# A change to a kernel

A Trainium2 kernel in raw Bass. Each change is traced through the code before it is run; then its result is given, and at the end why.

## The inputs

The reference program's inputs, by name, type and shape:

~~~text
r_dense_features: float32 [512, 128]
ids: int32 [512, 26]
tbl_0: float32 [1250, 128]
tbl_1: float32 [1000, 128]
tbl_2: float32 [1250, 128]
tbl_3: float32 [1250, 128]
tbl_4: float32 [12500, 128]
tbl_5: float32 [1250, 128]
tbl_6: float32 [125000, 128]
tbl_7: float32 [1000, 128]
tbl_8: float32 [12500, 128]
tbl_9: float32 [1250, 128]
tbl_10: float32 [1250, 128]
tbl_11: float32 [1250, 128]
tbl_12: float32 [12500, 128]
tbl_13: float32 [1000, 128]
tbl_14: float32 [12500, 128]
tbl_15: float32 [12500, 128]
tbl_16: float32 [1000, 128]
tbl_17: float32 [12500, 128]
tbl_18: float32 [1250, 128]
tbl_19: float32 [1000, 128]
tbl_20: float32 [1250, 128]
tbl_21: float32 [1000, 128]
tbl_22: float32 [12500, 128]
tbl_23: float32 [1000, 128]
tbl_24: float32 [1250, 128]
tbl_25: float32 [1000, 128]
W_top1: float32 [607, 512]
b_top1: float32 [512]
W_top2: float32 [512, 256]
b_top2: float32 [256]
W_top3: float32 [256, 1]
~~~

## The kernel

This version passes the check below.

~~~python
from contextlib import ExitStack
import numpy as np
import concourse.bass as bass
from concourse import mybir
F32 = mybir.dt.float32
F32R = mybir.dt.float32r
I32 = mybir.dt.int32
ALU = mybir.AluOpType
ACT = mybir.ActivationFunctionType
TABLES = 26
FEATURES = TABLES + 1
SLOTS = 32
COLUMNS = 14
PAIR_PARTS = 4
HOT = (0, 2, 1, 7, 13, 16, 19, 21, 23, 25)
HOT_PARTS = (10, 10, 8, 8, 8, 8, 8, 8, 8, 8)
STEPS = ((0, 8, 2), (0, 0, 8), (1, 8, 2), (1, 0, 8)) + tuple((n, 0, 8) for n in range(2, len(HOT)))
STEP_PARTS = 8
GATHERED = tuple(i for i in range(TABLES) if i not in HOT)
UNIT, BLOCK = 32, 64
TOGETHER = 4
GROUPS = len(GATHERED) // TOGETHER
UNITS_PER_TILE = 4
GATHERS = UNITS_PER_TILE * GROUPS
RING = 4
TURN_EARLY = {5 + u: u for u in range(7)}
EARLY = len(TURN_EARLY)
WARM = (4, 4, 4, 2)
FEATURE_OF = (0, *(1 + i for i in HOT), *(1 + i for i in GATHERED))
def pair_places():
    for k in range(4):
        for g in range(SLOTS):
            for i in range(PAIR_PARTS):
                c = 4 * i + k
                if g >= FEATURES or c >= COLUMNS:
                    yield 32 * k + g, i, None, False
                elif c + 1 <= g <= c + 13:
                    yield 32 * k + g, i, (c, g), False
                elif c + COLUMNS < FEATURES and g != c + COLUMNS:
                    yield 32 * k + g, i, (min(g, c + COLUMNS), max(g, c + COLUMNS)), True
                else:
                    yield 32 * k + g, i, None, False
FREE_ROWS = ((27, 5, 0, 4), (59, 5, 0, 4), (91, 5, 0, 3), (123, 3, 0, 3), (64, 64, 3, 1))
def dense_places():
    return [(p, i) for row, rows, part, parts in FREE_ROWS for p in range(row, row + rows) for i in range(part, part + parts)]
def pieces():
    whole = [(n * BLOCK, BLOCK) for n in range(7)]
    return whole + [(7 * BLOCK, UNIT), (7 * BLOCK + UNIT, UNIT)]
PIECES = pieces()
def pieces_through(sample):
    return sum(first + count <= sample for first, count in PIECES)
def dlrm_program(nc, ids, gathered_tables, hot_ids, hot_tables, dense_t, w_pairs, w_again, w2, columns, late_rows, y):
    dim, batch = dense_t.shape
    P = 128
    tiles, units, blocks = batch // P, batch // UNIT, batch // BLOCK
    tile_blocks, quads = P // BLOCK, BLOCK // 4
    hidden1, hidden2 = w_pairs.shape[2], w2.shape[1]
    n1, n2 = hidden1 // P, hidden2 // P
    n_hot = len(HOT)
    table_ring, ids_ring = 3, 4
    n_steps = len(STEPS)
    hot_list = [(n, c) for n, (of, first, count) in enumerate(STEPS) for c in range(count)]
    act_share = [i for i, (n, c) in enumerate(hot_list) if c == 5]
    assert GROUPS == 4 and len(GATHERED) % TOGETHER == 0 and hidden1 == 512 and 1 + n_hot + len(GATHERED) == FEATURES
    with ExitStack() as ctx:
        def sbuf(name, shape, dt=F32):
            return ctx.enter_context(nc.sbuf_tensor(name, shape, dt))
        def psum(name, shape):
            return ctx.enter_context(nc.psum_tensor(name, shape, F32))
        def sem(name):
            return ctx.enter_context(nc.semaphore(name))
        ids_sb = sbuf("ids_sb", [P, tiles + 1, GATHERS], I32)
        row_at = sbuf("row_at", [P, tiles, GATHERS], I32)
        rows = sbuf("rows", [P, units, GROUPS, dim])
        whole_t = sbuf("whole_t", [P, 1 + n_hot, batch])
        features_t = sbuf("features_t", [P, RING * BLOCK, SLOTS])
        pairs = sbuf("pairs", [P, 2, 2, PAIR_PARTS, P])
        late_sb = sbuf("late_sb", [P, PAIR_PARTS], I32)
        w_pairs_sb = sbuf("w_pairs_sb", [P, PAIR_PARTS, hidden1])
        w_again_sb = sbuf("w_again_sb", [P, PAIR_PARTS, hidden1])
        w2_sb = sbuf("w2_sb", [P, n1, hidden2])
        columns_sb = sbuf("columns_sb", [P, n1 + n2 + n2])
        b1_sb, b2_sb, w3_sb = columns_sb[:, 0:n1], columns_sb[:, n1:n1 + n2], columns_sb[:, n1 + n2:n1 + 2 * n2]
        hidden1_t = sbuf("hidden1_t", [P, n1, P])
        hidden2_t = sbuf("hidden2_t", [P, 2, n2, P])
        y_row = sbuf("y_row", [1, batch])
        ident = sbuf("ident", [P, P])
        row_ids = sbuf("row_ids", [P, 2, max(HOT_PARTS)])
        hot_ids_sb = sbuf("hot_ids_sb", [P, ids_ring, batch], I32)
        table_sb = sbuf("table_sb", [P, table_ring, STEP_PARTS * dim])
        table_hi = sbuf("table_hi", [P, 3, STEP_PARTS * dim], F32R)
        table_lo = sbuf("table_lo", [P, 3, STEP_PARTS * dim], F32R)
        distance = sbuf("distance", [P, 2, batch])
        one_hot = sbuf("one_hot", [P, 2, STEP_PARTS, batch], F32R)
        turn_ps = psum("turn_ps", [P, 2, 512])
        gram_ps = psum("gram_ps", [P, 2, quads, 2 * SLOTS])
        layer1_ps = psum("layer1_ps", [P, 512])
        layer2_ps = psum("layer2_ps", [P, 512])
        ids_in, dense_in, rows_found = sem("ids_in"), sem("dense_in"), sem("rows_found")
        hot_ids_in = [sem(f"hot_ids_in{n}") for n in range(n_hot)]
        hot_in = [sem(f"hot_in{n}") for n in range(n_steps)]
        weights_in, pair_weights_in = sem("weights_in"), sem("pair_weights_in")
        w_summed, start_zeroed = sem("w_summed"), sem("start_zeroed")
        w_banked = sem("w_banked")
        ident_zeroed, ident_made, row_ids_made = sem("ident_zeroed"), sem("ident_made"), sem("row_ids_made")
        hi_made, hi_banked, lo_made, distance_made = sem("hi_made"), sem("hi_banked"), sem("lo_made"), sem("distance_made")
        one_hot_dve, one_hot_act = sem("one_hot_dve"), sem("one_hot_act")
        step_used, whole_made = sem("step_used"), sem("whole_made")
        dense_joined = [sem(f"dense_joined{t}") for t in range(tiles)]
        rows_in = [sem(f"rows_in{u}") for u in range(units)]
        first_ids_in = sem("first_ids_in")
        last_rows_in = sem("last_rows_in")
        turned, placed = sem("turned"), sem("placed")
        whole_placed, first_placed = sem("whole_placed"), sem("first_placed")
        gram_done, pairs_act, pairs_dve, folded = sem("gram_done"), sem("pairs_act"), sem("pairs_dve"), sem("folded")
        layer1_done, layer1_out = sem("layer1_done"), sem("layer1_out")
        layer2_done, layer2_out, layer2_out_dve = sem("layer2_done"), sem("layer2_out"), sem("layer2_out_dve")
        layer3_done, y_out, y_stored = sem("layer3_done"), sem("y_out"), sem("y_stored")
        n_pair_loads, n_other_loads = 2, 3
        slots = features_t[:, :, :].rearrange("p b s -> p s b")
        first_gathered = 1 + n_hot
        def ring_at(n):
            return n % RING * BLOCK
        flat_features = features_t[:, :, :].rearrange("p b s -> p (b s)")
        def turned_at(u):
            return turn_ps[:, u % 2, :]
        def unit_columns(u):
            at = ring_at(u // 2) + u % 2 * UNIT
            return features_t[:, at:at + UNIT, first_gathered:FEATURES]
        def turned_unit(u):
            return turned_at(u).rearrange("p (b s) -> p b s", s=TOGETHER * GROUPS)
        last_turned = turned_at(units)[:, 0:UNIT * TOGETHER].rearrange("p (b s) -> p b s", s=TOGETHER)
        def pair_block(n, j, k):
            count = len(range(k, COLUMNS, 4))
            first, size = PIECES[n]
            b, nq = first % P + j, size // 4
            at = 2 * COLUMNS * (j % 2)
            src = gram_ps[32 * j:32 * j + FEATURES, n % 2, 0:nq, at:at + 2 * COLUMNS].rearrange("p q (h c) -> p q h c", h=2)
            src = src[:, :, :, k:k + 4 * (count - 1) + 1:4].rearrange("p q h i -> p h i q")
            return pairs[32 * k:32 * k + FEATURES, first // P % 2, :, 0:count, b:b + 4 * (nq - 1) + 1:4], src
        def quadrants_of_act(n):
            return (0,) if n == 7 else (0, 1)
        def hot_bank(n):
            return gram_ps[:, (n + n_hot) % 2, 0:quads // 2, :].rearrange("p q c -> p (q c)")
        banks = [layer1_ps[:, :], layer2_ps[:, :], gram_ps[:, 0, quads // 2:, :].rearrange("p q c -> p (q c)")]
        weight_banks = [layer1_ps[:, :], layer2_ps[:, :]]
        banked = [(n, c, min(count - c, 4)) for n, (of, first, count) in enumerate(STEPS) for c in range(0, count, 4)]
        def banked_before(n):
            return len([at for at in banked if at[0] < n])
        def columns_of(c, count):
            return slice(c * dim, (c + count) * dim)
        def row_id(n, c):
            of, first, count = STEPS[n]
            return row_ids[:, int(HOT_PARTS[of] != STEP_PARTS), first + c:first + c + 1]
        def last_of_table(n):
            return n + 1 == n_steps or STEPS[n + 1][0] != STEPS[n][0]
        def one_hot_at(i):
            n, c = hot_list[i]
            return one_hot[:, n % 2, c, :]
        def parts_made(n, of_act):
            return len([i for i, (m, c) in enumerate(hot_list) if m < n and (i in act_share) == of_act])
        layer1_at = [layer1_ps[:, m * P:(m + 1) * P] for m in range(n1)]
        layer2_at = [layer2_ps[:, m * P:(m + 1) * P] for m in range(n2)]
        layer3_at = layer2_ps[0:1, n2 * P:(n2 + 1) * P]
        spare = [gram_ps[:, n, h * (quads // 2):h * (quads // 2) + 2, :].rearrange("p q c -> p (q c)")
                 for n in range(2) for h in range(2)]
        last_layer1_at = [layer1_ps[:, 0:P], turn_ps[:, 0, 0:P], turn_ps[:, 1, 0:P], spare[3]]
        last_layer2_at = [spare[1], spare[2]]
        last_layer3_at = spare[0][0:1, :]
        def table_of(n):
            of, first, count = STEPS[n]
            at = (sum(HOT_PARTS[:of]) + first) * dim
            return hot_tables[:, at:at + count * dim]
        y_line = y.rearrange("(o b) c -> o (b c)", o=1)
        with nc.Block() as block:
            @block.sync
            def _(sp):
                sp.dma_start(ids_sb[:, 0:2, :], ids[:, 0:2, :]).then_inc(first_ids_in, 16)
                for n, (of, first, count) in enumerate(STEPS):
                    if of != STEPS[n - 1][0] or n == 0:
                        if of >= ids_ring:
                            sp.wait_ge(one_hot_dve, parts_made(n - ids_ring + 1, False))
                            sp.wait_ge(one_hot_act, parts_made(n - ids_ring + 1, True))
                        sp.dma_start(hot_ids_sb[:, of % ids_ring, :], hot_ids[of:of + 1, :].broadcast_to([P, batch])).then_inc(hot_ids_in[of], 16)
                    if n >= table_ring:
                        sp.wait_ge(lo_made, banked_before(n - table_ring + 1))
                    if n >= 2:
                        sp.dma_start(table_sb[:, n % table_ring, 0:count * dim], table_of(n)).then_inc(hot_in[n], 16)
                    if n == 1:
                        sp.dma_start(ids_sb[:, 2:, :], ids[:, 2:, :]).then_inc(ids_in, 16)
                    if n == 2:
                        sp.dma_start(whole_t[:, 0, :], dense_t).then_inc(dense_in, 16)
                sp.dma_start(w_pairs_sb[:, :, :], w_pairs).then_inc(pair_weights_in, 16)
                sp.dma_start(w_again_sb[:, :, :], w_again).then_inc(pair_weights_in, 16)
                sp.dma_start(w2_sb[:, :, :], w2.rearrange("(c p) n -> p c n", p=P)).then_inc(weights_in, 16)
                def join_dense(t):
                    at = 0
                    for row, rows, part, parts in FREE_ROWS:
                        sp.dma_start(pairs[row:row + rows, t % 2, 0, part:part + parts, :],
                                     dense_t[at:at + rows * parts, t * P:(t + 1) * P].rearrange("(r i) b -> r i b", i=parts)
                                     ).then_inc(dense_joined[t], 16)
                        at += rows * parts
                sp.wait_ge(start_zeroed, 2)
                join_dense(0)
                join_dense(1)
                for t in range(tiles - 2):
                    sp.wait_ge(layer1_done, (t + 1) * n1)
                    join_dense(t + 2)
                    sp.wait_ge(y_out, t + 1)
                    sp.dma_start(y_line[:, t * P:(t + 1) * P], y_row[0:1, t * P:(t + 1) * P]).then_inc(y_stored, 16)
                sp.wait_ge(y_out, tiles)
                sp.dma_start(y_line[:, (tiles - 2) * P:], y_row[0:1, (tiles - 2) * P:]).then_inc(y_stored, 16)
                sp.wait_ge(y_stored, 16 * (tiles - 1))
            @block.gpsimd
            def _(pool):
                nc.gpsimd.memset(ident[:, :], 0.0).then_inc(ident_zeroed, 1)
                for kind, parts in enumerate((STEP_PARTS, max(HOT_PARTS))):
                    nc.gpsimd.iota(row_ids[:, kind, 0:parts], pattern=[[1, parts]], base=0, channel_multiplier=parts,
                                   allow_small_or_imprecise_dtypes=True).then_inc(row_ids_made, 1)
                pool.wait_ge(ident_zeroed, 1)
                nc.gpsimd.affine_select(out=ident[:, :], in_=ident[:, :], compare_op=ALU.not_equal, fill=1.0,
                                        base=0, pattern=[[-1, P]], channel_multiplier=1).then_inc(ident_made, 1)
                for t in range(tiles):
                    pool.wait_ge(rows_found, 1 + min(t, 1))
                    for h in range(UNITS_PER_TILE):
                        for m in range(GROUPS):
                            at = h * GROUPS + m
                            pool.indirect_dma_start(rows[:, UNITS_PER_TILE * t + h, m, :], None, gathered_tables,
                                                    bass.IndirectOffsetOnAxis(ap=row_at[:, t, at:at + 1], axis=0)
                                                    ).then_inc(last_rows_in if t == tiles - 1 and at == GATHERS - 1
                                                               else rows_in[UNITS_PER_TILE * t + h], 16)
            @block.scalar
            def _(act):
                act.dma_start(table_sb[:, 0, 0:STEPS[0][2] * dim], table_of(0)).then_inc(hot_in[0], 16)
                act.dma_start(table_sb[:, 1, :], table_of(1)).then_inc(hot_in[1], 16)
                act.dma_start(columns_sb[:, :], columns).then_inc(weights_in, 16)
                act.dma_start(late_sb[:, :], late_rows).then_inc(weights_in, 16)
                def place_unit(u):
                    if u // 2 >= RING:
                        act.wait_ge(gram_done, u // 2 - RING + 1)
                    if u >= EARLY:
                        act.wait_ge(turned, u - EARLY + 1)
                    else:
                        act.wait_ge(step_used, [n for n, early in TURN_EARLY.items() if early == u][0] + 1)
                    act.copy(unit_columns(u), turned_unit(u)).then_inc(placed, 1)
                def place_last_unit():
                    u, most = units - 1, TOGETHER * (GROUPS - 1)
                    act.wait_ge(gram_done, u // 2 - RING + 1)
                    act.wait_ge(turned, u - EARLY + 1)
                    act.copy(unit_columns(u)[:, :, 0:most], turned_unit(u)[:, :, 0:most]).then_inc(placed, 1)
                    act.wait_ge(turned, u - EARLY + 2)
                    act.copy(unit_columns(u)[:, :, most:], last_turned).then_inc(placed, 1)
                def act_part(n):
                    at = [hot_list[i][0] for i in act_share].index(n)
                    return at, act_share[at]
                def distance_part(n):
                    of = STEPS[n][0]
                    at, i = act_part(n)
                    act.wait_ge(hot_ids_in[of], 16)
                    if at >= 2:
                        act.wait_ge(one_hot_act, at - 1)
                    nc.scalar.activation(distance[:, at % 2, :], hot_ids_sb[:, of % ids_ring, :], ACT.Abs, scale=-1.0,
                                         bias=row_id(*hot_list[i])).then_inc(distance_made, 1)
                def one_hot_part(n):
                    at, i = act_part(n)
                    if n >= 2:
                        act.wait_ge(step_used, n - 1)
                    act.wait_ge(distance_made, at + 1)
                    nc.scalar.activation(one_hot_at(i), distance[:, at % 2, :], ACT.Relu, scale=-1.0,
                                         bias=1.0).then_inc(one_hot_act, 1)
                def high_part(n):
                    act.wait_ge(hot_in[n], 16)
                    if n >= 3:
                        act.wait_ge(step_used, n - 2)
                    own = columns_of(0, STEPS[n][2])
                    nc.scalar.activation(table_hi[:, n % 3, own], table_sb[:, n % table_ring, own], ACT.Copy).then_inc(hi_made, 1)
                def bank_high(n):
                    for at, (step, c, count) in enumerate(banked):
                        if step == n:
                            if at >= 3:
                                act.wait_ge(lo_made, at - 2)
                            act.wait_ge(hi_made, n + 1)
                            nc.scalar.activation(banks[at % 3][:, 0:count * dim], table_hi[:, n % 3, columns_of(c, count)].bitcast(F32),
                                                 ACT.Copy).then_inc(hi_banked, 1)
                def copy_whole(n):
                    of = STEPS[n][0]
                    act.wait_ge(step_used, n + 1)
                    for first, end in ((0, BLOCK), (BLOCK, RING * BLOCK)) if of == n_hot - 1 else ((0, RING * BLOCK),):
                        act.copy(features_t[:, first:end, 1 + of], hot_bank(of)[:, first:end]).then_inc(first_placed, 1)
                    nc.scalar.activation(whole_t[:, 1 + of, RING * BLOCK:], hot_bank(of)[:, RING * BLOCK:], ACT.Copy).then_inc(whole_made, 1)
                def bank_weights(parts):
                    act.wait_ge(pair_weights_in, 16 * n_pair_loads)
                    for i in parts:
                        if i < 2:
                            act.wait_ge(lo_made, len(banked))
                        else:
                            act.wait_ge(w_summed, i - 1)
                        nc.scalar.activation(weight_banks[i % 2], w_again_sb[:, i, :], ACT.Copy).then_inc(w_banked, 1)
                high_part(0)
                bank_high(0)
                high_part(1)
                bank_high(1)
                act.wait_ge(row_ids_made, 2)
                distance_part(1)
                one_hot_part(1)
                high_part(2)
                bank_high(2)
                high_part(3)
                bank_high(3)
                for n in range(2, n_steps):
                    if STEPS[n][2] == STEP_PARTS:
                        one_hot_part(n)
                    if last_of_table(n - 1):
                        copy_whole(n - 1)
                    if n + 2 < n_steps:
                        high_part(n + 2)
                    if n + 1 < n_steps and STEPS[n + 1][2] == STEP_PARTS:
                        distance_part(n + 1)
                    if n + 2 < n_steps:
                        bank_high(n + 2)
                    if n == n_steps - 1:
                        bank_weights((0, 1))
                    if n - 1 in TURN_EARLY:
                        place_unit(TURN_EARLY[n - 1])
                    if n == n_steps - 1:
                        bank_weights((2, 3))
                copy_whole(n_steps - 1)
                place_unit(TURN_EARLY[n_steps - 1])
                place_unit(7)
                def pairs_of_act(n, quadrants=(0, 1)):
                    act.wait_ge(gram_done, n + 1)
                    for j in quadrants:
                        for k in range(4):
                            last = act.copy(*pair_block(n, j, k))
                    if j == quadrants_of_act(n)[-1]:
                        last.then_inc(pairs_act, 1)
                def layer1_relu(t, at):
                    for m in range(n1):
                        if t < tiles - 1:
                            act.wait_ge(layer1_done, (t + 1) * n1)
                        else:
                            act.wait_ge(layer1_done, t * n1 + m + 1)
                        nc.scalar.activation(hidden1_t[:, m, :], at[m], ACT.Relu, bias=b1_sb[:, m:m + 1]).then_inc(layer1_out, 1)
                def layer2_relu(t, at, parts=range(n2)):
                    act.wait_ge(layer2_done, t + 1)
                    for m in parts:
                        nc.scalar.activation(hidden2_t[:, t % 2, m, :], at[m], ACT.Relu, bias=b2_sb[:, m:m + 1]).then_inc(layer2_out, 1)
                def results(t, at):
                    act.wait_ge(layer3_done, t + 1)
                    nc.scalar.activation(y_row[0:1, t * P:(t + 1) * P], at, ACT.Copy).then_inc(y_out, 1)
                act.wait_ge(weights_in, 16 * n_other_loads)
                pairs_of_act(0)
                pairs_of_act(1)
                place_unit(8)
                pairs_of_act(2)
                place_unit(9)
                layer1_relu(0, layer1_at)
                pairs_of_act(3)
                place_unit(10)
                layer2_relu(0, layer2_at)
                pairs_of_act(4)
                place_unit(11)
                results(0, layer3_at)
                layer1_relu(1, layer1_at)
                pairs_of_act(5, (0,))
                place_unit(12)
                place_unit(13)
                pairs_of_act(5, (1,))
                layer2_relu(1, layer2_at)
                pairs_of_act(6, (0,))
                place_unit(14)
                pairs_of_act(6, (1,))
                results(1, layer3_at)
                pairs_of_act(7, (0,))
                place_last_unit()
                layer1_relu(2, layer1_at)
                pairs_of_act(8)
                layer2_relu(2, layer2_at)
                layer1_relu(tiles - 1, last_layer1_at)
                layer2_relu(tiles - 1, last_layer2_at, range(n2 - 1))
                results(2, layer3_at)
                results(tiles - 1, last_layer3_at)
            @block.vector
            def _(dve):
                nc.vector.memset(features_t[:, :, FEATURES:SLOTS], 0.0).then_inc(start_zeroed, 1)
                dve.wait_ge(first_ids_in, 16)
                nc.vector.tensor_tensor(row_at[:, 0, :], ids_sb[:, 1, :], ids_sb[:, 0, :], ALU.add).then_inc(rows_found, 1)
                nc.vector.memset(pairs[:, :, :, :, :], 0.0).then_inc(start_zeroed, 1)
                dve.wait_ge(ids_in, 16)
                starts = ids_sb[:, 0:1, :].broadcast_to([P, tiles - 1, GATHERS])
                nc.vector.tensor_tensor(row_at[:, 1:, :], ids_sb[:, 2:, :], starts, ALU.add).then_inc(rows_found, 1)
                dve.wait_ge(row_ids_made, 2)
                def place_whole(n):
                    dve.wait_ge(gram_done, n - RING + 1)
                    at = ring_at(n)
                    nc.vector.tensor_copy(slots[:, 0:first_gathered, at:at + BLOCK],
                                          whole_t[:, :, n * BLOCK:(n + 1) * BLOCK]).then_inc(whole_placed, 1)
                def low_pieces(n, pieces):
                    for at in [at for at, (step, c, count) in enumerate(banked) if step == n][pieces]:
                        step, c, count = banked[at]
                        own = columns_of(c, count)
                        dve.wait_ge(hi_banked, at + 1)
                        nc.vector.tensor_tensor(table_lo[:, n % 3, own], table_sb[:, n % table_ring, own],
                                                banks[at % 3][:, 0:count * dim], ALU.subtract).then_inc(lo_made, 1)
                first_piece, second_piece = slice(0, 1), slice(1, None)
                for i, (n, c) in enumerate(hot_list):
                    of = STEPS[n][0]
                    if c == 0:
                        dve.wait_ge(hot_ids_in[of], 16)
                        if n >= 2:
                            dve.wait_ge(step_used, n - 1)
                    if i not in act_share:
                        nc.vector.tensor_scalar(one_hot_at(i), hot_ids_sb[:, of % ids_ring, :], row_id(n, c),
                                                None, ALU.is_equal).then_inc(one_hot_dve, 1)
                    if n == 0 and c == 1:
                        low_pieces(0, first_piece)
                    if n == 1 and c == 4:
                        low_pieces(1, first_piece)
                        low_pieces(1, second_piece)
                    if n + 1 < n_steps and n > 0:
                        if c == (7 if n == 1 else min(2, STEPS[n][2] - 1)):
                            low_pieces(n + 1, first_piece)
                        if c == (7 if n == 1 else min(6, STEPS[n][2] - 1)):
                            low_pieces(n + 1, second_piece)
                dve.wait_ge(dense_in, 16)
                nc.vector.tensor_copy(slots[:, 0, 0:RING * BLOCK], whole_t[:, 0, 0:RING * BLOCK]).then_inc(whole_placed, RING)
                for n in range(PAIR_PARTS):
                    dve.wait_ge(w_banked, n + 1)
                    nc.vector.tensor_tensor(w_pairs_sb[:, n, :], w_pairs_sb[:, n, :], weight_banks[n % 2], ALU.add).then_inc(w_summed, 1)
                dve.wait_ge(whole_made, n_hot)
                def pairs_of_dve(n):
                    dve.wait_ge(gram_done, n + 1)
                    for j in [j for j in range(4) if j not in quadrants_of_act(n)]:
                        for k in range(4):
                            last = nc.vector.tensor_copy(*pair_block(n, j, k))
                    last.then_inc(pairs_dve, 1)
                def fold(n):
                    dve.wait_ge(pairs_act, n + 1)
                    dve.wait_ge(pairs_dve, n + 1)
                    first, size = PIECES[n]
                    dve.wait_ge(dense_joined[first // P], 16 * len(FREE_ROWS))
                    b = first % P
                    both = pairs[:, first // P % 2, :, :, b:b + size]
                    late = late_sb[:, :].rearrange("p (i o) -> p i o", o=1).broadcast_to([P, PAIR_PARTS, size])
                    nc.vector.copy_predicated(both[:, 0], late, both[:, 1]).then_inc(folded, 1)
                dve.wait_ge(weights_in, 16 * n_other_loads)
                pairs_of_dve(0)
                pairs_of_dve(1)
                fold(0)
                fold(1)
                place_whole(4)
                pairs_of_dve(2)
                fold(2)
                pairs_of_dve(3)
                fold(3)
                place_whole(5)
                pairs_of_dve(4)
                fold(4)
                place_whole(6)
                pairs_of_dve(5)
                fold(5)
                place_whole(7)
                pairs_of_dve(6)
                pairs_of_dve(7)
                fold(6)
                fold(7)
                pairs_of_dve(8)
                fold(8)
                dve.wait_ge(layer2_done, tiles)
                nc.vector.tensor_scalar(hidden2_t[:, (tiles - 1) % 2, n2 - 1, :], last_layer2_at[n2 - 1], b2_sb[:, n2 - 1:n2], 0.0,
                                        ALU.add, ALU.max).then_inc(layer2_out_dve, 1)
            @block.tensor
            def _(pe):
                def turn_unit(u):
                    if u >= 2:
                        pe.wait_ge(placed, u - 1)
                    pe.wait_ge(rows_in[u], 16 * GROUPS)
                    for m in range(GROUPS):
                        out = turned_unit(u)[:, :, m * TOGETHER:(m + 1) * TOGETHER].rearrange("p b s -> p s b")
                        last = nc.tensor.transpose(out, rows[:, u, m, :], ident[:, :])
                    if u >= EARLY:
                        last.then_inc(turned, 1)
                def turn_last_unit():
                    u = units - 1
                    pe.wait_ge(placed, u - 1)
                    pe.wait_ge(rows_in[u], 16 * (GROUPS - 1))
                    for m in range(GROUPS - 1):
                        out = turned_unit(u)[:, :, m * TOGETHER:(m + 1) * TOGETHER].rearrange("p b s -> p s b")
                        last = nc.tensor.transpose(out, rows[:, u, m, :], ident[:, :])
                    last.then_inc(turned, 1)
                    pe.wait_ge(placed, u)
                    pe.wait_ge(last_rows_in, 16)
                    nc.tensor.transpose(last_turned.rearrange("p b s -> p s b"), rows[:, u, GROUPS - 1, :], ident[:, :]).then_inc(turned, 1)
                def products(n):
                    first, size = PIECES[n]
                    of = first // BLOCK
                    pe.wait_ge(whole_placed, of + 1)
                    pe.wait_ge(first_placed, n_hot + min(of, 1))
                    pe.wait_ge(placed, (first + size) // UNIT + (first + size == batch))
                    if n < 2:
                        pe.wait_ge(whole_made, n_hot - 1 + n)
                    else:
                        pe.wait_ge(pairs_act, n - 1)
                        pe.wait_ge(pairs_dve, n - 1)
                    for q in range(size // 4):
                        for h in range(2):
                            b = ring_at(of) + first % BLOCK + q * 4 + 2 * h
                            last = nc.tensor.matmul(gram_ps[64 * h:64 * h + SLOTS + FEATURES, n % 2, q, 0:4 * COLUMNS],
                                                    flat_features[:, b * SLOTS:b * SLOTS + SLOTS + FEATURES],
                                                    features_t[:, b:b + 2, 0:2 * COLUMNS], start=True, stop=True)
                    last.then_inc(gram_done, 1)
                def layer1_pairs(t, m, at):
                    pe.wait_ge(folded, pieces_through((t + 1) * P))
                    for i in range(PAIR_PARTS):
                        last = nc.tensor.matmul(at[m], w_pairs_sb[:, i, m * P:(m + 1) * P], pairs[:, t % 2, 0, i, :],
                                                start=(i == 0), stop=(i == PAIR_PARTS - 1))
                    last.then_inc(layer1_done, 1)
                def layer1(t, parts):
                    if t >= 1:
                        pe.wait_ge(layer1_out, t * n1)
                    for m in parts:
                        layer1_pairs(t, m, layer1_at)
                def layer2(t, at, parts=range(n2)):
                    pe.wait_ge(layer1_out, (t + 1) * n1)
                    if t >= 1:
                        pe.wait_ge(y_out, t)
                    for m in parts:
                        for i in range(n1):
                            last = nc.tensor.matmul(at[m], w2_sb[:, i, m * P:(m + 1) * P],
                                                    hidden1_t[:, i, :], start=(i == 0), stop=(i == n1 - 1))
                    if m == n2 - 1:
                        last.then_inc(layer2_done, 1)
                def layer3(t, at, of_act, of_dve):
                    pe.wait_ge(layer2_out, of_act)
                    if of_dve > 0:
                        pe.wait_ge(layer2_out_dve, of_dve)
                    for i in range(n2):
                        last = nc.tensor.matmul(at, w3_sb[:, i:i + 1], hidden2_t[:, t % 2, i, :], start=(i == 0), stop=(i == n2 - 1))
                    last.then_inc(layer3_done, 1)
                pe.wait_ge(ident_made, 1)
                for copies in WARM:
                    idents = ident[:, :].rearrange("p (o c) -> p o c", o=1).broadcast_to([P, copies, P])
                    nc.tensor.matmul(turn_ps[:, 1, 0:copies * P], ident[:, :], idents, start=True, stop=True)
                for i, (n, c) in enumerate(hot_list):
                    of, first, count = STEPS[n]
                    if c == STEP_PARTS - 2 and n in TURN_EARLY:
                        turn_unit(TURN_EARLY[n])
                    if c == 0 and of >= 2:
                        pe.wait_ge(whole_made, of - 1)
                    if c == 0:
                        pe.wait_ge(hi_made, n + 1)
                    if c % 4 == 0:
                        pe.wait_ge(lo_made, banked.index((n, c, min(count - c, 4))) + 1)
                    if i in act_share:
                        pe.wait_ge(one_hot_act, act_share.index(i) + 1)
                    else:
                        pe.wait_ge(one_hot_dve, i + 1 - len([a for a in act_share if a < i]))
                    own = columns_of(c, 1)
                    begins, ends = n == 0 or of != STEPS[n - 1][0], last_of_table(n)
                    nc.tensor.matmul(hot_bank(of), table_hi[:, n % 3, own], one_hot_at(i),
                                     start=(begins and c == 0), stop=False)
                    last = nc.tensor.matmul(hot_bank(of), table_lo[:, n % 3, own], one_hot_at(i),
                                            start=False, stop=(ends and c == count - 1))
                    if c == count - 1:
                        last.then_inc(step_used, 1)
                turn_unit(7)
                products(0)
                products(1)
                turn_unit(8)
                products(2)
                turn_unit(9)
                pe.wait_ge(w_summed, PAIR_PARTS)
                layer1(0, (0, 1, 2, 3))
                products(3)
                turn_unit(10)
                layer2(0, layer2_at)
                products(4)
                layer1(1, (0, 1))
                turn_unit(11)
                layer3(0, layer3_at, n2, 0)
                layer1(1, (2, 3))
                products(5)
                turn_unit(12)
                layer2(1, layer2_at, (0,))
                turn_unit(13)
                layer2(1, layer2_at, (1,))
                products(6)
                turn_unit(14)
                layer3(1, layer3_at, 2 * n2, 0)
                layer1(2, (0,))
                products(7)
                layer1(2, (1, 2))
                turn_last_unit()
                layer1(2, (3,))
                products(8)
                layer2(2, layer2_at)
                for m in range(n1):
                    layer1_pairs(tiles - 1, m, last_layer1_at)
                for i in range(n1):
                    pe.wait_ge(layer1_out, (tiles - 1) * n1 + i + 1)
                    for m in range(n2):
                        last = nc.tensor.matmul(last_layer2_at[m], w2_sb[:, i, m * P:(m + 1) * P],
                                                hidden1_t[:, i, :], start=(i == 0), stop=(i == n1 - 1))
                last.then_inc(layer2_done, 1)
                layer3(2, layer3_at, 3 * n2, 0)
                layer3(tiles - 1, last_layer3_at, tiles * n2 - 1, 1)
def kernel(**inputs):
    import numpy as _np
    import concourse.bacc as _bacc
    from concourse import mybir as _mybir
    from concourse.bass_utils import run_bass_kernel_spmd as _run
    nc = _bacc.Bacc("TRN2", target_bir_lowering=False, num_devices=1)
    arrays = {}
    def give(name, a):
        a = _np.ascontiguousarray(a)
        arrays[f"in_{name}"] = a
        return nc.dram_tensor(f"in_{name}", a.shape, _mybir.dt.from_np(a.dtype), kind="ExternalInput").ap()
    w1 = _np.asarray(inputs["W_top1"])
    dim = inputs["r_dense_features"].shape[1]
    pair_row = {}
    for a in range(FEATURES):
        for b in range(a + 1, FEATURES):
            pair_row[a, b] = dim + len(pair_row)
    w_pairs = _np.zeros((128, PAIR_PARTS, w1.shape[1]), w1.dtype)
    late_rows = _np.zeros((128, PAIR_PARTS), _np.int32)
    for p, i, pair, late in pair_places():
        late_rows[p, i] = late
        if pair is not None:
            w_pairs[p, i] = w1[pair_row[tuple(sorted(FEATURE_OF[s] for s in pair))]]
    w_again = _np.zeros_like(w_pairs)
    for d, (p, i) in enumerate(dense_places()):
        w_pairs[p, i] = w1[d]
        w_again[p, i] = w1[dim + len(pair_row) + d]
    columns = _np.concatenate([_np.asarray(inputs[n]).reshape(-1, 128).T for n in ("b_top1", "b_top2", "W_top3")], axis=1)
    tables = [_np.asarray(inputs[f"tbl_{i}"]) for i in range(TABLES)]
    ids = _np.asarray(inputs["ids"])
    by_unit = ids[:, list(GATHERED)].reshape(-1, UNITS_PER_TILE, UNIT, GROUPS, TOGETHER)
    by_unit = by_unit.transpose(4, 2, 0, 1, 3).reshape(128, -1, UNITS_PER_TILE * GROUPS)
    starts = _np.cumsum([0] + [tables[i].shape[0] for i in GATHERED])[:-1].astype(_np.int32)
    unit_starts = _np.tile(_np.repeat(starts.reshape(GROUPS, TOGETHER).T, UNIT, axis=0), UNITS_PER_TILE)
    table_starts = unit_starts.astype(_np.int32)
    hot_tables = []
    for i, parts in zip(HOT, HOT_PARTS):
        padded = _np.zeros((128 * parts, dim), w1.dtype)
        padded[:tables[i].shape[0]] = tables[i]
        hot_tables.append(padded.reshape(128, parts * dim))
    args = [
        give("ids", _np.concatenate([table_starts[:, None], by_unit], axis=1)),
        give("gathered_tables", _np.concatenate([tables[i] for i in GATHERED])),
        give("hot_ids", ids.T[list(HOT)]),
        give("hot_tables", _np.concatenate(hot_tables, axis=1)),
        give("dense_t", _np.asarray(inputs["r_dense_features"]).T),
        give("w_pairs", w_pairs),
        give("w_again", w_again),
        give("w2", inputs["W_top2"]),
        give("columns", columns),
        give("late_rows", late_rows),
    ]
    y = nc.dram_tensor("y", (inputs["ids"].shape[0], 1), _mybir.dt.float32, kind="ExternalOutput").ap()
    dlrm_program(nc, *args, y)
    r = _run(nc, [arrays], core_ids=[0])
    return r.results[0]["y"]
~~~

## The check

Each version is built for the chip and then run in the instruction-level simulator with its race detector on. The run must end, and the outputs must be finite and agree with the reference within bounds. A version can fail by a data race, a semaphore race, a deadlock, NaN or inf, wrong values, a read of memory that it has not written, or a refusal by the build. The simulator fills memory that was never written with NaN and refuses most reads of bytes that still belong to an earlier tile.

## Change 1, to the kernel above

~~~diff
--- before.py
+++ after.py
@@ -49,7 +49,7 @@
 PIECES = pieces()
 def pieces_through(sample):
     return sum(first + count <= sample for first, count in PIECES)
-def dlrm_program(nc, ids, gathered_tables, hot_ids, hot_tables, dense_t, w_pairs, w_again, w2, columns, late_rows, y):
+def dlrm_program(nc, ids, gathered_tables, hot_ids, hot_tables, dense_t, w_pairs, w_again, w2, columns, last_rows, late_rows, y):
     dim, batch = dense_t.shape
     P = 128
     tiles, units, blocks = batch // P, batch // UNIT, batch // BLOCK
@@ -79,11 +79,12 @@
         w_pairs_sb = sbuf("w_pairs_sb", [P, PAIR_PARTS, hidden1])
         w_again_sb = sbuf("w_again_sb", [P, PAIR_PARTS, hidden1])
         w2_sb = sbuf("w2_sb", [P, n1, hidden2])
-        columns_sb = sbuf("columns_sb", [P, n1 + n2 + n2])
-        b1_sb, b2_sb, w3_sb = columns_sb[:, 0:n1], columns_sb[:, n1:n1 + n2], columns_sb[:, n1 + n2:n1 + 2 * n2]
+        b1_sb = sbuf("b1_sb", [P, n1])
+        last_rows_sb = sbuf("last_rows_sb", [P, 2, hidden2])
         hidden1_t = sbuf("hidden1_t", [P, n1, P])
-        hidden2_t = sbuf("hidden2_t", [P, 2, n2, P])
-        y_row = sbuf("y_row", [1, batch])
+        biased2 = sbuf("biased2", [P, 2, hidden2])
+        weighed2 = sbuf("weighed2", [P, 2, hidden2])
+        y_columns = sbuf("y_columns", [P, tiles])
         ident = sbuf("ident", [P, P])
         row_ids = sbuf("row_ids", [P, 2, max(HOT_PARTS)])
         hot_ids_sb = sbuf("hot_ids_sb", [P, ids_ring, batch], I32)
@@ -114,9 +115,9 @@
         whole_placed, first_placed = sem("whole_placed"), sem("first_placed")
         gram_done, pairs_act, pairs_dve, folded = sem("gram_done"), sem("pairs_act"), sem("pairs_dve"), sem("folded")
         layer1_done, layer1_out = sem("layer1_done"), sem("layer1_out")
-        layer2_done, layer2_out, layer2_out_dve = sem("layer2_done"), sem("layer2_out"), sem("layer2_out_dve")
-        layer3_done, y_out, y_stored = sem("layer3_done"), sem("y_out"), sem("y_stored")
-        n_pair_loads, n_other_loads = 2, 3
+        layer2_done, layer2_biased = sem("layer2_done"), sem("layer2_biased")
+        y_out, y_stored = sem("y_out"), sem("y_stored")
+        n_pair_loads, n_other_loads = 2, 4
         slots = features_t[:, :, :].rearrange("p b s -> p s b")
         first_gathered = 1 + n_hot
         def ring_at(n):
@@ -160,18 +161,13 @@
         def parts_made(n, of_act):
             return len([i for i, (m, c) in enumerate(hot_list) if m < n and (i in act_share) == of_act])
         layer1_at = [layer1_ps[:, m * P:(m + 1) * P] for m in range(n1)]
-        layer2_at = [layer2_ps[:, m * P:(m + 1) * P] for m in range(n2)]
-        layer3_at = layer2_ps[0:1, n2 * P:(n2 + 1) * P]
-        spare = [gram_ps[:, n, h * (quads // 2):h * (quads // 2) + 2, :].rearrange("p q c -> p (q c)")
-                 for n in range(2) for h in range(2)]
-        last_layer1_at = [layer1_ps[:, 0:P], turn_ps[:, 0, 0:P], turn_ps[:, 1, 0:P], spare[3]]
-        last_layer2_at = [spare[1], spare[2]]
-        last_layer3_at = spare[0][0:1, :]
+        layer2_at = [layer2_ps[:, h * hidden2:(h + 1) * hidden2] for h in range(2)]
+        spare = gram_ps[:, 1, quads // 2:quads // 2 + 2, :].rearrange("p q c -> p (q c)")
+        last_layer1_at = [layer1_ps[:, 0:P], turn_ps[:, 0, 0:P], turn_ps[:, 1, 0:P], spare]
         def table_of(n):
             of, first, count = STEPS[n]
             at = (sum(HOT_PARTS[:of]) + first) * dim
             return hot_tables[:, at:at + count * dim]
-        y_line = y.rearrange("(o b) c -> o (b c)", o=1)
         with nc.Block() as block:
             @block.sync
             def _(sp):
@@ -193,6 +189,7 @@
                 sp.dma_start(w_pairs_sb[:, :, :], w_pairs).then_inc(pair_weights_in, 16)
                 sp.dma_start(w_again_sb[:, :, :], w_again).then_inc(pair_weights_in, 16)
                 sp.dma_start(w2_sb[:, :, :], w2.rearrange("(c p) n -> p c n", p=P)).then_inc(weights_in, 16)
+                sp.dma_start(last_rows_sb[:, :, :], last_rows.broadcast_to([P, 2, hidden2])).then_inc(weights_in, 16)
                 def join_dense(t):
                     at = 0
                     for row, rows, part, parts in FREE_ROWS:
@@ -200,17 +197,19 @@
                                      dense_t[at:at + rows * parts, t * P:(t + 1) * P].rearrange("(r i) b -> r i b", i=parts)
                                      ).then_inc(dense_joined[t], 16)
                         at += rows * parts
+                def store(t):
+                    sp.wait_ge(y_out, t + 1)
+                    sp.dma_start(y[t * P:(t + 1) * P, :], y_columns[:, t:t + 1]).then_inc(y_stored, 16)
                 sp.wait_ge(start_zeroed, 2)
                 join_dense(0)
                 join_dense(1)
                 for t in range(tiles - 2):
                     sp.wait_ge(layer1_done, (t + 1) * n1)
                     join_dense(t + 2)
-                    sp.wait_ge(y_out, t + 1)
-                    sp.dma_start(y_line[:, t * P:(t + 1) * P], y_row[0:1, t * P:(t + 1) * P]).then_inc(y_stored, 16)
-                sp.wait_ge(y_out, tiles)
-                sp.dma_start(y_line[:, (tiles - 2) * P:], y_row[0:1, (tiles - 2) * P:]).then_inc(y_stored, 16)
-                sp.wait_ge(y_stored, 16 * (tiles - 1))
+                    store(t)
+                store(tiles - 2)
+                store(tiles - 1)
+                sp.wait_ge(y_stored, 16 * tiles)
             @block.gpsimd
             def _(pool):
                 nc.gpsimd.memset(ident[:, :], 0.0).then_inc(ident_zeroed, 1)
@@ -233,7 +232,7 @@
             def _(act):
                 act.dma_start(table_sb[:, 0, 0:STEPS[0][2] * dim], table_of(0)).then_inc(hot_in[0], 16)
                 act.dma_start(table_sb[:, 1, :], table_of(1)).then_inc(hot_in[1], 16)
-                act.dma_start(columns_sb[:, :], columns).then_inc(weights_in, 16)
+                act.dma_start(b1_sb[:, :], columns).then_inc(weights_in, 16)
                 act.dma_start(late_sb[:, :], late_rows).then_inc(weights_in, 16)
                 def place_unit(u):
                     if u // 2 >= RING:
@@ -335,19 +334,14 @@
                     if j == quadrants_of_act(n)[-1]:
                         last.then_inc(pairs_act, 1)
                 def layer1_relu(t, at):
+                    if t >= 1:
+                        act.wait_ge(layer2_done, t)
                     for m in range(n1):
                         if t < tiles - 1:
                             act.wait_ge(layer1_done, (t + 1) * n1)
                         else:
                             act.wait_ge(layer1_done, t * n1 + m + 1)
                         nc.scalar.activation(hidden1_t[:, m, :], at[m], ACT.Relu, bias=b1_sb[:, m:m + 1]).then_inc(layer1_out, 1)
-                def layer2_relu(t, at, parts=range(n2)):
-                    act.wait_ge(layer2_done, t + 1)
-                    for m in parts:
-                        nc.scalar.activation(hidden2_t[:, t % 2, m, :], at[m], ACT.Relu, bias=b2_sb[:, m:m + 1]).then_inc(layer2_out, 1)
-                def results(t, at):
-                    act.wait_ge(layer3_done, t + 1)
-                    nc.scalar.activation(y_row[0:1, t * P:(t + 1) * P], at, ACT.Copy).then_inc(y_out, 1)
                 act.wait_ge(weights_in, 16 * n_other_loads)
                 pairs_of_act(0)
                 pairs_of_act(1)
@@ -357,29 +351,21 @@
                 layer1_relu(0, layer1_at)
                 pairs_of_act(3)
                 place_unit(10)
-                layer2_relu(0, layer2_at)
                 pairs_of_act(4)
                 place_unit(11)
-                results(0, layer3_at)
                 layer1_relu(1, layer1_at)
                 pairs_of_act(5, (0,))
                 place_unit(12)
                 place_unit(13)
                 pairs_of_act(5, (1,))
-                layer2_relu(1, layer2_at)
                 pairs_of_act(6, (0,))
                 place_unit(14)
                 pairs_of_act(6, (1,))
-                results(1, layer3_at)
                 pairs_of_act(7, (0,))
                 place_last_unit()
                 layer1_relu(2, layer1_at)
                 pairs_of_act(8)
-                layer2_relu(2, layer2_at)
                 layer1_relu(tiles - 1, last_layer1_at)
-                layer2_relu(tiles - 1, last_layer2_at, range(n2 - 1))
-                results(2, layer3_at)
-                results(tiles - 1, last_layer3_at)
             @block.vector
             def _(dve):
                 nc.vector.memset(features_t[:, :, FEATURES:SLOTS], 0.0).then_inc(start_zeroed, 1)
@@ -443,6 +429,12 @@
                     both = pairs[:, first // P % 2, :, :, b:b + size]
                     late = late_sb[:, :].rearrange("p (i o) -> p i o", o=1).broadcast_to([P, PAIR_PARTS, size])
                     nc.vector.copy_predicated(both[:, 0], late, both[:, 1]).then_inc(folded, 1)
+                def score(t):
+                    dve.wait_ge(layer2_done, t + 1)
+                    nc.vector.tensor_tensor(biased2[:, t % 2, :], layer2_at[t % 2], last_rows_sb[:, 0, :], ALU.add).then_inc(layer2_biased, 1)
+                    dve.wait_ge(layer2_biased, t + 1)
+                    nc.vector.scalar_tensor_tensor(weighed2[:, t % 2, :], biased2[:, t % 2, :], 0.0, last_rows_sb[:, 1, :], ALU.max, ALU.mult,
+                                                   accum_out=y_columns[:, t:t + 1]).then_inc(y_out, 1)
                 dve.wait_ge(weights_in, 16 * n_other_loads)
                 pairs_of_dve(0)
                 pairs_of_dve(1)
@@ -454,21 +446,22 @@
                 pairs_of_dve(3)
                 fold(3)
                 place_whole(5)
+                score(0)
                 pairs_of_dve(4)
                 fold(4)
                 place_whole(6)
                 pairs_of_dve(5)
                 fold(5)
                 place_whole(7)
+                score(1)
                 pairs_of_dve(6)
                 pairs_of_dve(7)
                 fold(6)
                 fold(7)
                 pairs_of_dve(8)
                 fold(8)
-                dve.wait_ge(layer2_done, tiles)
-                nc.vector.tensor_scalar(hidden2_t[:, (tiles - 1) % 2, n2 - 1, :], last_layer2_at[n2 - 1], b2_sb[:, n2 - 1:n2], 0.0,
-                                        ALU.add, ALU.max).then_inc(layer2_out_dve, 1)
+                score(2)
+                score(3)
             @block.tensor
             def _(pe):
                 def turn_unit(u):
@@ -520,23 +513,17 @@
                         pe.wait_ge(layer1_out, t * n1)
                     for m in parts:
                         layer1_pairs(t, m, layer1_at)
-                def layer2(t, at, parts=range(n2)):
-                    pe.wait_ge(layer1_out, (t + 1) * n1)
+                def layer2(t):
                     if t >= 1:
-                        pe.wait_ge(y_out, t)
-                    for m in parts:
-                        for i in range(n1):
-                            last = nc.tensor.matmul(at[m], w2_sb[:, i, m * P:(m + 1) * P],
-                                                    hidden1_t[:, i, :], start=(i == 0), stop=(i == n1 - 1))
-                    if m == n2 - 1:
-                        last.then_inc(layer2_done, 1)
-                def layer3(t, at, of_act, of_dve):
-                    pe.wait_ge(layer2_out, of_act)
-                    if of_dve > 0:
-                        pe.wait_ge(layer2_out_dve, of_dve)
-                    for i in range(n2):
-                        last = nc.tensor.matmul(at, w3_sb[:, i:i + 1], hidden2_t[:, t % 2, i, :], start=(i == 0), stop=(i == n2 - 1))
-                    last.then_inc(layer3_done, 1)
+                        pe.wait_ge(layer2_biased, t)
+                    for i in range(n1):
+                        if t == tiles - 1:
+                            pe.wait_ge(layer1_out, t * n1 + i + 1)
+                        elif i == 0:
+                            pe.wait_ge(layer1_out, (t + 1) * n1)
+                        last = nc.tensor.matmul(layer2_at[t % 2], hidden1_t[:, i, :], w2_sb[:, i, :],
+                                                start=(i == 0), stop=(i == n1 - 1))
+                    last.then_inc(layer2_done, 1)
                 pe.wait_ge(ident_made, 1)
                 for copies in WARM:
                     idents = ident[:, :].rearrange("p (o c) -> p o c", o=1).broadcast_to([P, copies, P])
@@ -573,37 +560,27 @@
                 layer1(0, (0, 1, 2, 3))
                 products(3)
                 turn_unit(10)
-                layer2(0, layer2_at)
+                layer2(0)
                 products(4)
                 layer1(1, (0, 1))
                 turn_unit(11)
-                layer3(0, layer3_at, n2, 0)
                 layer1(1, (2, 3))
                 products(5)
                 turn_unit(12)
-                layer2(1, layer2_at, (0,))
+                layer2(1)
                 turn_unit(13)
-                layer2(1, layer2_at, (1,))
                 products(6)
                 turn_unit(14)
-                layer3(1, layer3_at, 2 * n2, 0)
                 layer1(2, (0,))
                 products(7)
                 layer1(2, (1, 2))
                 turn_last_unit()
                 layer1(2, (3,))
                 products(8)
-                layer2(2, layer2_at)
+                layer2(2)
                 for m in range(n1):
                     layer1_pairs(tiles - 1, m, last_layer1_at)
-                for i in range(n1):
-                    pe.wait_ge(layer1_out, (tiles - 1) * n1 + i + 1)
-                    for m in range(n2):
-                        last = nc.tensor.matmul(last_layer2_at[m], w2_sb[:, i, m * P:(m + 1) * P],
-                                                hidden1_t[:, i, :], start=(i == 0), stop=(i == n1 - 1))
-                last.then_inc(layer2_done, 1)
-                layer3(2, layer3_at, 3 * n2, 0)
-                layer3(tiles - 1, last_layer3_at, tiles * n2 - 1, 1)
+                layer2(tiles - 1)
 def kernel(**inputs):
     import numpy as _np
     import concourse.bacc as _bacc
@@ -631,7 +608,8 @@
     for d, (p, i) in enumerate(dense_places()):
         w_pairs[p, i] = w1[d]
         w_again[p, i] = w1[dim + len(pair_row) + d]
-    columns = _np.concatenate([_np.asarray(inputs[n]).reshape(-1, 128).T for n in ("b_top1", "b_top2", "W_top3")], axis=1)
+    columns = _np.asarray(inputs["b_top1"]).reshape(-1, 128).T
+    last_rows = _np.stack([_np.asarray(inputs[n]).reshape(-1) for n in ("b_top2", "W_top3")])[None]
     tables = [_np.asarray(inputs[f"tbl_{i}"]) for i in range(TABLES)]
     ids = _np.asarray(inputs["ids"])
     by_unit = ids[:, list(GATHERED)].reshape(-1, UNITS_PER_TILE, UNIT, GROUPS, TOGETHER)
@@ -654,6 +632,7 @@
         give("w_again", w_again),
         give("w2", inputs["W_top2"]),
         give("columns", columns),
+        give("last_rows", last_rows),
         give("late_rows", late_rows),
     ]
     y = nc.dram_tensor("y", (inputs["ids"].shape[0], 1), _mybir.dt.float32, kind="ExternalOutput").ap()
~~~

### Trace

1. Hunks in order.
- The signature gains `last_rows` between `columns` and `late_rows`.
- SBUF: `columns_sb`, `hidden2_t`, `y_row` go; `b1_sb`, `last_rows_sb`, `biased2`, `weighed2`, `y_columns` come.
- Semaphores: `layer2_out`, `layer2_out_dve`, `layer3_done` go; `layer2_biased` comes; `n_other_loads` becomes 4.
- PSUM views: `layer2_at` is two halves of `layer2_ps`; `spare` is one slice of `gram_ps`; the layer 3 views go.
- SP: a load of `last_rows`, and one `store(t)` per tile.
- ACT: loads `b1_sb`; `layer1_relu` gains a `layer2_done` wait; `layer2_relu` and `results` go.
- DVE: `score(t)` is added at four places; the last `tensor_scalar` goes.
- PE: `layer2(t)` swaps its operands; `layer3` goes.
- Host: `columns` holds only b_top1; `last_rows` is a [1, 2, hidden2] stack.

2. Sizes. Four 128-column parts make hidden1 512. `FREE_ROWS` names 20+20+15+9+64 = 128 places, so dim = 128. The old `last_layer2_at` had two entries, so n2 = 2 and hidden2 = 256. Batch is 512, tiles = 4.

3. SBUF in bytes per partition. Old: ids and row_at 576, rows 32768, whole_t 22528, features_t 32768, pairs 8192, late 16, two w_pairs-sized tensors 16384, w2 4096, columns 32, hidden1_t 2048, hidden2_t 2048, y_row 2048, ident 512, row_ids 80, hot_ids 8192, three table tensors 36864, distance 4096, one_hot 32768. Total 206016. New: minus 32, 2048, 2048; plus 16, 2048, 2048, 2048, 16, giving 208064. The Trainium skill's SBUF page gives about 208 KiB usable, 212992 bytes. It fits with about 4,800 bytes left, more than small alignment padding takes.

4. Layer 2 arithmetic. `matmul(layer2_at[t % 2], hidden1_t[:, i, :], w2_sb[:, i, :])` has stationary [128 hidden, 128 samples] and moving [128 hidden, 256], so the output is [128 samples, 256] fp32, 1024 bytes, half of one bank. `start` falls only on i = 0 and nothing else accumulates in that bank meanwhile. The score is max(x + b2, 0) * w3 summed over 256 columns, which equals the old layer 3. `last_rows_sb[:, 0, :]` is b_top2 and `[:, 1, :]` is W_top3, matching the host's stack order.

5. Operands of `score`. The add takes one PSUM input and one SBUF input, which VectorE may do. The second instruction takes two SBUF inputs that both start at partition 0, an immediate 0.0, and writes SBUF. The accumulator output is [128, 1]. Does it sum? The Trainium skill does not spell out this form's reduction; a plain sum is the evident reading. This is a residual doubt.

6. Read after write on one engine: `biased2` is written and then read. `dve.wait_ge(layer2_biased, t + 1)` sits between, and the producer carries that increment. Nothing stale is read.

7. Reuse of `biased2` and `weighed2`. `score(2)` overwrites slot 0, last used by `score(0)`. Both are on VectorE, a strict FIFO, with many instructions and the completed increments of `score(1)` between: `score(2)` waits for `layer2_done` 3, and PE's `layer2(2)` waited for `layer2_biased` 2, raised by an instruction after `score(0)`'s second one. `score(3)` against `score(1)` runs through `layer2_biased` 3 likewise.

8. Bank `layer2_ps`: PE writes one half while VectorE may read the other, which would collide by bank and quadrant. For t = 1, 2, 3 `pe.wait_ge(layer2_biased, t)` requires every earlier read finished, and `dve.wait_ge(layer2_done, t + 1)` holds the read until the write ends. At t = 0 the former users are the weight banks, whose reads end at `w_summed` 4, awaited before `layer1(0)`. ACT no longer touches this bank after that. Ordered on both sides.

9. `hidden1_t`: does tile t's relu overwrite columns still read by `layer2(t-1)`? The removed `layer2_relu` used to hold that wait. The added `act.wait_ge(layer2_done, t)` replaces it for t = 1, 2, 3.

10. Loads. `weights_in` receives w2, last_rows, b1 and late: 4 × 16 = 64, and ACT and DVE wait for 64. PE reads `w2_sb` only after `layer1_out`, raised by ACT past that wait. The host gives `columns` as [128, 4], matching `b1_sb`; the argument order matches the signature. `last_rows` [1, 2, 256] broadcasts to [128, 2, 256] as a source, which may repeat.

11. Deadlock, first trip. PE: `products(3)`, `turn_unit(10)` (placed 9), `layer2(0)` needing `layer1_out` 4. ACT gives it after `place_unit(9)`, whose `turn_unit(9)` is earlier on PE. DVE sits at `score(0)` after `fold(3)` and `place_whole(5)`; `fold(3)` needs `pairs_act` 4, given after `layer1_relu(0)` with gram_done 4. `layer2(0)` needs nothing from DVE beyond folds 0 and 1. It proceeds.

12. Middle trip. `products(4)` needs `pairs_dve` 3 and whole_placed 5; `layer1(1)` needs `folded` 4; `products(5)` needs `pairs_dve` 4 and whole_placed 6: all precede `score(0)`. `layer2(1)` needs `layer1_out` 8 and `layer2_biased` 1. `products(6)` needs `pairs_dve` 5, whole_placed 7 and placed 14; `turn_unit(13)` precedes it. `layer1(2, (0,))` needs `folded` 6, before `score(1)` on DVE; `fold(5)` waits for `pairs_act` 6, which needs unit 13 turned, after `layer2(1)`, which depends only on `score(0)`. `products(7)` needs `pairs_dve` 6 and whole_placed 8, before `score(1)`. No cycle.

13. Last trips. `layer2(2)` needs `layer1_out` 12 and `layer2_biased` 2; ACT's `layer1_relu(2)` needs `layer2_done` 2, already raised. The last `layer1_pairs` need `folded` 9, before `score(2)`. ACT's last relu needs `layer2_done` 3 and `layer1_done` 13 to 16; `layer2(3)` needs `layer2_biased` 3 from `score(2)`, which needs only `layer2_done` 3. It ends.

14. Last layer 1 banks. `spare` is quads 8:10 of half 1, identical to the old `spare[3]`. Piece 5 last read that bank and `folded` 9 covers it; pieces 7 and 8 use only quads 0:8. The `turn_ps` reads end at placed 17, awaited by `products(8)`. `layer1_ps` reads end at `layer1_out` 12, awaited by `layer2(2)`. ACT and PE then use different banks for different m.

15. Reuse of `pairs` and the removed waits. ACT's piece 4 writes follow `layer1_done` 4 in `layer1_relu(0)`; DVE's follow gram_done 5, which PE raises after `layer1(0)`. Piece 6 has the same shape with `layer1(1)`. The joins wait for `layer1_done` 4 and 8. SP's `store(0)` waits for y_out 1 before `join_dense(3)`; `score(0)` does not need that join, and fold 6 comes after `score(1)`.

16. Stores. Column t of `y_columns` is read after y_out t + 1, while later scores write other columns. The DMA [128, 1] to `y[t*P:(t+1)*P, :]` matches in shape. The final wait of 64 equals four stores. If the increment were attached before the accumulator write lands, this would race; the printed code attaches it to the one call that carries `accum_out`.

17. Weighing. No certain fault stands. The riskiest new access is PE writing the other half of `layer2_ps` while VectorE reads, closed by `pe.wait_ge(layer2_biased, t)`. What remains is the accumulator form's reduction and increment, and the builder's exact space limit. The forecast is a pass.

Verdict before the run: it passes the check (chance of passing: 89 in 100).

### Result

The version passed the check. It also gave the right result on a Trainium2 chip.

## Why change 1 passed

A near version failed with a data race:

~~~text
PsumBankConflict: PSUM bank conflict (core 0): PE WRITE(layer2_ps) and the earlier DVE READ(layer2_ps) both use PSUM bank 7, partitions 0-31, and nothing orders them: the earlier instruction is DVE instruction #144 and engine PE is only synchronized with DVE instructions through #143.
Prior Instruction I-913 : DVE TensorTensor wait:S[layer2_done]>=1 out=[dt.float32@biased2_set:[[256, 128], [1, 256]]] in=[dt.float32@layer2_ps_set:[[512, 128], [1, 256]], dt.float32@last_rows_sb_set:[[512, 128], [1, 256]]] op=AluOpType.add  update:S[layer2_biased]++1
[cut]
~~~

From that version to this one:

~~~diff
--- before.py
+++ after.py
@@ -83,6 +83,6 @@
         last_rows_sb = sbuf("last_rows_sb", [P, 2, hidden2])
         hidden1_t = sbuf("hidden1_t", [P, n1, P])
-        biased2 = sbuf("biased2", [P, hidden2])
-        weighed2 = sbuf("weighed2", [P, hidden2])
+        biased2 = sbuf("biased2", [P, 2, hidden2])
+        weighed2 = sbuf("weighed2", [P, 2, hidden2])
         y_columns = sbuf("y_columns", [P, tiles])
         ident = sbuf("ident", [P, P])
@@ -432,7 +432,7 @@
                 def score(t):
                     dve.wait_ge(layer2_done, t + 1)
-                    nc.vector.tensor_tensor(biased2[:, :], layer2_at[t % 2], last_rows_sb[:, 0, :], ALU.add).then_inc(layer2_biased, 1)
+                    nc.vector.tensor_tensor(biased2[:, t % 2, :], layer2_at[t % 2], last_rows_sb[:, 0, :], ALU.add).then_inc(layer2_biased, 1)
                     dve.wait_ge(layer2_biased, t + 1)
-                    nc.vector.scalar_tensor_tensor(weighed2[:, :], biased2[:, :], 0.0, last_rows_sb[:, 1, :], ALU.max, ALU.mult,
+                    nc.vector.scalar_tensor_tensor(weighed2[:, t % 2, :], biased2[:, t % 2, :], 0.0, last_rows_sb[:, 1, :], ALU.max, ALU.mult,
                                                    accum_out=y_columns[:, t:t + 1]).then_inc(y_out, 1)
                 dve.wait_ge(weights_in, 16 * n_other_loads)
@@ -515,6 +515,6 @@
                         layer1_pairs(t, m, layer1_at)
                 def layer2(t):
-                    if t >= 2:
-                        pe.wait_ge(layer2_biased, t - 1)
+                    if t >= 1:
+                        pe.wait_ge(layer2_biased, t)
                     for i in range(n1):
                         if t == tiles - 1:
~~~

The easiest place to break was PSUM bank 7, which holds all of `layer2_ps`. `layer2_at` only splits its columns: without a wait, PE could write one half while VectorE is still reading the other. The PSUM page decides the case: two engines must not touch the same bank and quadrant at once, even at disjoint columns.

Here `layer2(t)` runs `pe.wait_ge(layer2_biased, t)` from t = 1. Each write therefore follows the completed add of every earlier tile, and `dve.wait_ge(layer2_done, t + 1)` holds each read until its write ends.

The near version had `if t >= 2:` with `pe.wait_ge(layer2_biased, t - 1)`. The read in the message waits for `layer2_done` >= 1, so it is the add of `score(0)`. The PE write is not printed in full. It is likely `layer2(1)`, which had no wait on `layer2_biased`; `layer2(2)` did wait for value 1, the increment carried by that add. The message fits: PE knew of DVE only through #143, and the add is #144.

In the kernel before the change, `pe.wait_ge(y_out, t)` ordered PE's next layer 2 write after ACT's last read of the bank.

The trace in hindsight. Step 8 decided it: it treats the two halves as one bank and tests t = 1, 2, 3 against the new wait. Step 9 rightly notes the other removed wait, on `hidden1_t`, and its replacement, `act.wait_ge(layer2_done, t)`. The byte total in step 3 recounts to 208064, with about 4,800 left. Steps 5 and 16 left the accumulator's sum and its increment as assumptions. The pass and the right result on the chip settle the sum and the space limit; for the increment, the detector reported no race, and the chip result is only consistent with it.

To carry over. When a PSUM bank is split into column halves for double buffering between TensorE and VectorE, check that each write waits for the previous tile's read of the other half, not just the last read of its own half.
